# A change to a kernel

A Trainium2 kernel in raw Bass. Each change is traced through the code before it is run; then its result is given, and at the end why.

## The inputs

From the reference program:

~~~python
kernel_name = 'mk_xattn_ffn_d4_seqx_r4_22c72f'
~~~

The reference program's inputs, by name, type and shape:

~~~text
x: float32 [8, 256, 256]
ctx_768: float32 [8, 256, 192]
mask_BxS2_bf1: bool [8, 256]
L0_xattn_Wq: float32 [256, 256]
L0_xattn_Wk: float32 [192, 256]
L0_xattn_Wv: float32 [192, 256]
L0_xattn_Wo: float32 [256, 256]
L0_ffn_Wr: float32 [256, 8]
L0_ffn_W1: float32 [8, 256, 1024]
L0_ffn_W2: float32 [8, 1024, 256]
L1_xattn_Wv: float32 [128, 256]
L1_xattn_bv: float32 [128]
L1_xattn_Wt: float32 [128, 192]
L1_xattn_bt: float32 [128]
L1_ffn_wqkv: float32 [2, 256, 1536]
L1_ffn_q_scale: float32 [2, 64]
L1_ffn_k_scale: float32 [2, 64]
L1_ffn_wo: float32 [2, 512, 256]
L1_ffn_ln_g: float32 [2, 256]
L1_ffn_ln_b: float32 [2, 256]
L1_ffn_w1: float32 [2, 256, 1364]
L1_ffn_b1: float32 [2, 1364]
L1_ffn_w2: float32 [2, 682, 256]
L1_ffn_b2: float32 [2, 256]
L2_xattn_Wq: float32 [256, 256]
L2_xattn_bq: float32 [256]
L2_xattn_Wk: float32 [192, 256]
L2_xattn_bk: float32 [256]
L2_xattn_Wv: float32 [192, 256]
L2_xattn_bv: float32 [256]
L2_xattn_Wo: float32 [256, 256]
L2_xattn_bo: float32 [256]
L2_xattn_scale: float32 [1]
L2_ffn_Wg: float32 [256, 8]
L2_ffn_W1: float32 [8, 256, 1024]
L2_ffn_b1: float32 [8, 1024]
L2_ffn_W2: float32 [8, 1024, 256]
L2_ffn_b2: float32 [8, 256]
L2_ffn_Ws1: float32 [256, 1024]
L2_ffn_bs1: float32 [1024]
L2_ffn_Ws2: float32 [1024, 256]
L2_ffn_bs2: float32 [256]
L3_xattn_Wq: float32 [256, 256]
L3_xattn_Wk: float32 [192, 256]
L3_xattn_Wv: float32 [192, 256]
L3_xattn_Wo: float32 [256, 256]
L3_xattn_bo: float32 [256]
L3_ffn_router_weight: float32 [16, 256]
L3_ffn_router_bias: float32 [16]
L3_ffn_w_gate: float32 [16, 128, 256]
L3_ffn_w_up: float32 [16, 128, 256]
L3_ffn_w_down: float32 [16, 256, 128]
~~~

## The kernel

This version passes the check below. Parts that the changes do not touch are left out, as marked.

~~~python
from contextlib import ExitStack
import numpy as np
import concourse.bass as bass
from concourse import mybir
F32 = mybir.dt.float32
BF16 = mybir.dt.bfloat16
F32R = mybir.dt.float32r
U8, U32, I32 = mybir.dt.uint8, mybir.dt.uint32, mybir.dt.int32
ALU = mybir.AluOpType
ACT = mybir.ActivationFunctionType
AX_X = mybir.AxisListType.X
ds = bass.ds
P = 128
B, S, D = 8, 256, 256
T = B * S
NT = T // P
KD = D // P
DC = 192
KC = [P, DC - P]
GROUP = 512
NG = T // GROUP
TPG = GROUP // P
# ... lines 23 to 25 left out
E, FF = 8, 1024
FC = FF // P
CAP = int(1.25 * T / E)
SLOT_ROWS = -(-(2 * T // P + E - 1) // 8) * 8 * P
E3, I3, NGRP3, TOPG3, TOPK3, SCALED3 = 16, 128, 4, 2, 4, 2.5
HSIM = 128
DEPTH, LH, LD, WIN = 2, 8, 64, 128
INNER = LH * LD
HID = int(D * 4 * 2 / 3)
HC_FF = -(-HID // P)
HPAD = HC_FF * P
QK_SCALE = 8.0
SIGNALS = """dve_step dve_pair pool_step variance powered normed turned xT_put kept mask_step ctx_staged qk_proj
qk_put v_proj v_put scored max_put max_turned q_topped scored_T exped weighed summed o_normed o_turned o_put y_done
y_added logits logitsT_put shifted chosen counted h_done h_put gated expert_used squared sq_summed rooted z_staged
# ... lines 41 to 51 stand in the diff
        self.sem, self.base = sem, base
    def __call__(self, n):
        return self.sem, self.base + n
    def spent(self, n):
        self.base += n
# ... lines 57 to 69 left out
        self.nc, self.ctx, self.dram, self.counts, self.tensors = nc, ctx, dram, {}, 0
# ... lines 71 to 74 left out
        self.xT = self.sb("xn_T", [P, KD, T])
        self.xn = self.sb("xn_tok", [P, NT, D])
        self.ctxT = self.sb("ctx_T", [P, 2, T])
        self.eye = self.sb("eye", [P, 3 * P])
        self.ident = self.eye[:, P:2 * P]
# ... lines 80 to 82 left out
        self.zero = self.sb("zero", [P, 1, D])
        self.ps = ctx.enter_context(nc.psum_tensor("ps", [P, 8, 512], F32))
    def sb(self, name, shape, dt=F32, ctx=None):
        self.tensors += 1
        return (ctx or self.ctx).enter_context(self.nc.sbuf_tensor(f"{name}_{self.tensors}", shape, dt))
    def sig(self, name):
        return self.counts[name]
    def keep_busy(self, n, bank, wide=3):
        for _ in range(n):
            self.nc.tensor.matmul(self.ps[:, bank, 0:wide * P], self.ones[:],
                                  self.ones[:].unsqueeze(1).to_broadcast([P, wide, P]), start=True, stop=True)
# ... lines 94 to 101 left out
        def _(dve):
            raise_signals(dve, 0)
        @block.tensor
        def _(pe):
            raise_signals(pe, 1)
        @block.scalar
        def _(act):
            raise_signals(act, 2)
        @block.gpsimd
        def _(pool):
            raise_signals(pool, 3)
            nc.gpsimd.memset(c.ones[:], 1.0).then_inc(set_up.sem, 1)
            nc.gpsimd.memset(c.half[:, 0], 0.5).then_inc(set_up.sem, 1)
            nc.gpsimd.memset(c.half[:, 1], -0.5).then_inc(set_up.sem, 1)
            nc.gpsimd.memset(c.zero[:], 0.0).then_inc(set_up.sem, 1)
            pool.sem_inc(set_up.sem, START)
            pool.wait_ge(*set_up(4))
# ... lines 119 to 123 left out
        def _(sp):
            sp.dma_start(c.dram["out"], c.x[:]).then_inc(stored.sem, 16)
            sp.wait_ge(*stored(16))
# ... lines 127 to 132 left out
class Moments:
# ... lines 134 to 137 left out
    def join(self, dve, step, at, means, squares, quarter, mean, total):
# ... lines 139 to 142 left out
        step.link(dve, nc.vector.tensor_tensor(square, q0, q1, ALU.add))
# ... lines 144 to 153 stand in the diff
        def sb(name, shape):
            return c.sb("ln_" + name, shape, ctx=ctx)
        rstd, var = sb("rstd", [P, NT]), sb("var", [P, NT])
        moments = Moments(c, sb, [P, NT])
        block = ctx.enter_context(nc.Block(no_gpsimd_drain=True))
# ... lines 159 to 174 left out
        def _(pool):
            for n, (lo, hi) in enumerate(NORM_GROUPS):
                pool.wait_ge(*variance(n + 1))
                nc.gpsimd.tensor_tensor(rstd[:, lo:hi], var[:, lo:hi], c.half[:, 1, lo:hi], ALU.pow
                                        ).then_inc(powered.sem, 1)
            pool.wait_ge(*powered(len(NORM_GROUPS)))
        if fetch:
            @block.sync
            def _(sp):
                fetch(sp)
# ... lines 185 to 191 stand in the diff
                    pe.wait_ge(*normed(t + 1))
                    for k in range(KD):
# ... lines 194 to 200 stand in the diff
                    act.wait_ge(*turned(t + 1))
                    nc.scalar.copy(c.xT[:, :, t * P:(t + 1) * P],
                                   c.ps[:, t % RING, 0:D].rearrange("p (k t) -> p k t", k=KD)).then_inc(put.sem, 1)
    stepped.spent(count[0])
    for sgn, n in ((variance, len(NORM_GROUPS)), (powered, len(NORM_GROUPS)), (normed, NT)):
        sgn.spent(n)
# ... lines 207 to 212 stand in the diff
    variance, powered = c.sig("variance"), c.sig("powered")
    raised, raised_put, first_set, first_made = c.sig("stats_raised"), c.sig("raised_put"), c.sig("first_set"), c.sig(
        "first_made")
    normed, turned, put = c.sig("normed"), c.sig("turned"), c.sig("xT_put")
    RING, H = 4, D // 2
    S_BANK, R_BANK, F_BANK = 5, 6, 5
    count = [0]
    with ctx:
        def sb(name, shape):
            return c.sb("sn_" + name, shape, ctx=ctx)
        half, var = sb("half", [P, 2, NT, 2]), sb("var", [P, NT])
        mr, up, first = sb("mr", [P, 2, NT]), sb("up", [P, 2, NT]), sb("first", [1, B])
        zn = sb("zn", [P, NT, D])
        by_half, by_row = Moments(c, lambda n, s: sb("h" + n, s), [P, NT, 2]), Moments(c, sb, [P, NT])
        block = ctx.enter_context(nc.Block(no_gpsimd_drain=True))
# ... lines 228 to 257 left out
        def _(pool):
            for n, (lo, hi) in enumerate(NORM_GROUPS):
                pool.wait_ge(*variance(n + 1))
                nc.gpsimd.tensor_tensor(mr[:, 1, lo:hi], var[:, lo:hi], c.half[:, 1, lo:hi], ALU.pow
                                        ).then_inc(powered.sem, 1)
            pool.wait_ge(*powered(len(NORM_GROUPS)))
        @block.sync
        def _(sp):
            fetch(sp)
# ... lines 267 to 315 left out
def xattn_phase(c, tag, masked=False, scale=0.25, biased=False, scale_in=False):
    nc, ctx, dram = c.nc, ExitStack(), c.dram
# ... lines 318 to 321 left out
    (loaded, mstep, k_proj, k_put, k_rest, q_proj, q_put, q_rest, stepped, variance, powered, normed, turned, x_put, v_proj, v_put, scored, max_put, max_turned, topped, scored_T, exped, weighed, o_put, o_turned, inverted, o_normed, on_turned, on_put, y_done, y_added, bias_added) = (
        c.sig(n) for n in names)
# ... lines 324 to 328 left out
    PAIRS, HALF, CH, HPCH, SLOTS = HEADS // 2, HEADS // 2, 4, 4, 8
# ... lines 330 to 338 left out
    with ctx:
        def sb(name, shape, dt=F32):
            return c.sb("xa_" + name, shape, dt, ctx)
# ... lines 342 to 354 left out
        ot, on, onT = sb("ot", [P, 2, CH, S]), sb("on", [P, 2, D]), sb("onT", [P, KD, S])
# ... lines 356 to 365 left out
        block = ctx.enter_context(nc.Block(no_gpsimd_drain=True))
        S_BANK, M_BANK, O_BANK, Y_BANK, W_BANK = 0, 3, 5, 6, 7
# ... lines 368 to 406 left out
                sp.dma_start(c.eye[:], dram["ident"]).then_inc(ident_in.sem, 16)
# ... lines 408 to 478 left out
                                 ).then_inc(c.sig("scratch_zeroed").sem, 16)
# ... lines 480 to 858 left out
            def add(b):
                dve.wait_ge(*y_done(b + 1))
                if biased:
                    dve.wait_ge(*bias_added(b + 1))
                xb = c.x[:, 2 * b:2 * b + 2].rearrange("p t d -> p (t d)")
                nc.vector.tensor_tensor(xb, xb, c.ps[:, Y_BANK], ALU.add).then_inc(y_added.sem, 1)
# ... lines 865 to 927 left out
    for par in range(2):
# ... lines 929 to 937 left out
def rank_rule(nc, dve, step, v, gt, eq, tri, rank):
    shape = [P, v.shape[1], v.shape[2], v.shape[2]]
    other, own = v.unsqueeze(2).to_broadcast(shape), v.unsqueeze(3).to_broadcast(shape)
    step.mark(nc.vector.tensor_tensor(gt, other, own, ALU.is_gt))
    step.link(dve, nc.vector.tensor_tensor(eq, other, own, ALU.is_equal))
# ... lines 943 to 970 stand in the diff
        m, s = sb("m", [P, NT]), sb("s", [P, NT])
        before, run = sb("before", [P, 2, NT, E]), sb("run", [P, NT, E])
        kept, spare, place = sb("kept", [P, NT]), sb("spare", [P, NT]), sb("place", [P, 2, NT])
        total, over = sb("total", [P, E]), sb("over", [P, E, NT - 1])
# ... lines 975 to 995 stand in the diff
            nc.tensor.matmul(c.ps[:, 7, NT * E:2 * NT * E], c.ones[:], flat, start=True, stop=True
                             ).then_inc(counted.sem, 1)
            if shared:
# ... lines 999 to 1007 stand in the diff
            if shared:
                shared.activate(act, 0)
        @block.vector
# ... lines 1011 to 1018 stand in the diff
                                    ).then_inc(shifted.sem, 1)
# ... lines 1020 to 1077 left out
                                                       s[:].unsqueeze(1).to_broadcast([P, 2, NT]), ALU.mult))
            if shared:
# ... lines 1080 to 1176 stand in the diff
    def rise(self, pe, g):
        nc, c = self.c.nc, self.c
        pe.wait_ge(*self.w_in(64))
        for f in range(FC):
            pe.wait_ge(*self.h_put(FC * g + max(f - 1, 0)))
# ... lines 1182 to 1184 left out
            ins.then_inc(self.h_done.sem, 1)
    def fall(self, pe, g):
# ... lines 1187 to 1189 left out
        for tt in range(TPG):
# ... lines 1191 to 1195 left out
            ins.then_inc(self.y_done.sem, 1)
    def activate(self, act, g):
        act.wait_ge(*self.w_in(64))
        for f in range(FC):
            act.wait_ge(*self.h_done(FC * g + f + 1))
            self.c.nc.scalar.activation(self.h[:, f], self.c.ps[:, f % 2, :], ACT.Silu, bias=self.b1[:, f:f + 1]
                                        ).then_inc(self.h_put.sem, 1)
    def add(self, dve, g):
        c = self.c
        for tt in range(TPG):
            dve.wait_ge(*self.y_done(TPG * g + tt + 1))
# ... lines 1207 to 1214 stand in the diff
        self.h_put.spent(FC * NG)
        self.y_done.spent(TPG * NG)
        self.y_added.spent(TPG * NG)
def expert_phases(c, tag):
    nc, ctx, first = c.nc, ExitStack(), tag == "L0f_"
    top = 1 if first else 2
# ... lines 1221 to 1229 stand in the diff
        firsts = c.sb("firsts", [1, E + 1], I32, ctx)
        passed = c.sb("passed", [P, NT], ctx=ctx) if first else None
        w1 = c.sb("ex_w1", [P, 2, KD, FF], ctx=ctx)
        w2 = c.sb("ex_w2", [P, 2, FC, D], ctx=ctx)
# ... lines 1234 to 1255 stand in the diff
                    e = 2 * i + par
# ... lines 1257 to 1265 stand in the diff
                for sgn, n in signals:
                    eng.wait_ge(*sgn(used * n))
# ... lines 1268 to 1335 stand in the diff
                                                   ).then_inc(summed.sem, 1)
                dve.wait_ge(*summed(top * t + top))
# ... lines 1338 to 1352 stand in the diff
        back[par + 2].spent(16 * top * QUART)
    h_done.spent(FC * tiles)
# ... lines 1355 to 1360 left out
    n, per = E3, E3 // NGRP3
# ... lines 1362 to 1397 left out
        v, gt, eq = q.choice[:, at], q.gt[:, at], q.eq[:, at]
# ... lines 1399 to 1414 left out
class GroupedRouter:
    def __init__(self, c, ctx):
        def sb(name, shape):
            return c.sb("gr_" + name, shape, F32, ctx)
        n, per = E3, E3 // NGRP3
        self.wr, self.cw = sb("wr", [P, KD, n]), sb("cw", [P, NT, n])
        self.tri4, self.tri16, self.bias = sb("tri4", [P, per, per]), sb("tri16", [P, n, n]), sb("bias", [P, 1, n])
# ... lines 1422 to 1431 stand in the diff
    h_put, h_lead, h_rest = c.sig("h_put"), c.sig("h_lead_put"), c.sig("h_rest_put")
    y_done, y_added, joined = c.sig("y_done"), c.sig("y_added"), c.sig("x_joined")
    UP = KD * I3
    WE = 2 * UP + D
    LG_BANK, PARKED, FIRST_JOIN = 7, 3, 4
    count = [0]
    with ctx:
# ... lines 1439 to 1442 left out
        sg, h = (c.sb("ge_" + n, [P, 2, GROUP], ctx=ctx) for n in ("gate", "h"))
# ... lines 1444 to 1456 stand in the diff
                expert(e, e % 2, True, None)
# ... lines 1458 to 1471 left out
        def _(sp):
            with sp.Fori(0, E3 // 2 - 1) as i:
                for par in range(2):
                    e = 2 * i + par
                    sp.wait_ge(*w_rest(e + 1))
                    sp.dma_start(w[:, par], c.dram["L3f_w"][ds(e + 2, 1)].squeeze(0)).then_inc(w_in[par].sem, 16)
        @block.tensor
        def _(pe):
# ... lines 1480 to 1493 left out
            def expert(e, par, more, parks):
                for g in range(NG):
# ... lines 1496 to 1498 left out
                    pe.wait_ge(*y_added(n * TPG))
                    if isinstance(e, int) and e == 0 and g == 0:
                        pe.wait_ge(*scored(1))
                    for tt in range(TPG):
                        rows = slice(tt * P, (tt + 1) * P)
                        for a, (hp, wp) in enumerate(((hh, wh), (hl, wh), (hh, wl))):
# ... lines 1505 to 1512 stand in the diff
        def _(act):
# ... lines 1514 to 1522 stand in the diff
                    act.wait_ge(*y_done((e - 1) * NG * TPG))
                nc.scalar.copy(wh[:, par], w[:, par]).then_inc(w_lead.sem, 1)
            def gate(e, par, g):
                n = e * NG + g
                act.wait_ge(*h_done(n + 1))
                act.wait_ge(*h_put(n - 1))
# ... lines 1529 to 1534 left out
            def expert(e, par, more, parks):
                for g in range(NG):
# ... lines 1537 to 1540 left out
                    act.wait_ge(*h_put(n + 1))
                    act.wait_ge(*y_done(TPG * (n - 1)))
                    nc.scalar.copy(hh[:, g % 2], h[:, g % 2]).then_inc(h_lead.sem, 1)
                    if g == 1 and more:
# ... lines 1545 to 1560 stand in the diff
            def rest_x(g):
                cols = slice(g * GROUP, (g + 1) * GROUP)
# ... lines 1563 to 1583 left out
        def _(dve):
# ... lines 1585 to 1590 left out
            def expert(e, par, more, parks):
                if parked(e):
                    return
                for g in range(NG):
# ... lines 1595 to 1603 left out
                    for tt in range(TPG):
                        dve.wait_ge(*y_done(TPG * n + tt + 1))
                        t = g * TPG + tt
                        nc.vector.scalar_tensor_tensor(c.x[:, t], c.ps[:, 4 + tt, 0:D], q.cw[:, t, ds(e, 1)],
                                                       c.x[:, t], ALU.mult, ALU.add).then_inc(y_added.sem, 1)
                    if parks:
                        dve.wait_ge(*y_added((n + 1) * TPG))
                        t = n - (FIRST_JOIN if parks == (0, 1) else FIRST_JOIN + 4) * NG
                        xt = c.x[:, ds(t, 1)].squeeze(1)
                        for m, a in enumerate(parks):
                            if m:
                                dve.wait_ge(*joined(2 * t + m))
                            nc.vector.scalar_tensor_tensor(xt, park[a][:, ds(t, 1)].squeeze(1),
                                                           q.cw[:, ds(t, 1), a],
# ... lines 1618 to 1632 stand in the diff
    joined.spent(PARKED * NT)
# ... lines 1634 to 1641 left out
def similarity_phase(c):
    nc, ctx = c.nc, ExitStack()
    loaded, projected = c.sig("weights_in"), c.sig("qk_proj")
    squared, summed, rooted, inverted, spread = (c.sig(n) for n in ("squared", "sq_summed", "rooted", "inverted",
                                                                    "spread"))
    dotted, added, step_s = c.sig("y_done"), c.sig("y_added"), c.sig("dve_step")
# ... lines 1648 to 1650 left out
        def sb(name, shape):
            return c.sb("si_" + name, shape, F32, ctx)
# ... lines 1653 to 1659 left out
        norm_phase(c, fetch=fetch)
        block = ctx.enter_context(nc.Block(no_gpsimd_drain=True))
# ... lines 1662 to 1723 left out
        def _(pool):
            for s in range(B):
                pool.wait_ge(*inverted(s // H + 1))
                pool.wait_ge(*dotted(s - 1))
                for kt in range(2):
                    ins = nc.gpsimd.tensor_scalar(diag[:, s % 2, kt], c.ident, inv[:, s, 1, kt:kt + 1], None, ALU.mult)
                ins.then_inc(spread.sem, 1)
            pool.wait_ge(*spread(B))
# ... lines 1732 to 1763 left out
    nc, ctx, dram = c.nc, ExitStack(), c.dram
# ... lines 1765 to 1771 left out
        def sb(name, shape):
            return c.sb("lp_" + name, shape, F32, ctx)
# ... lines 1774 to 1778 left out
        block = ctx.enter_context(nc.Block(no_gpsimd_drain=True))
        SETUP = 6
        @block.sync
        def _(sp):
            sp.dma_start(gain[:], dram["L1f_gain"][d].partition_broadcast(P)).then_inc(loaded.sem, 16)
            sp.dma_start(rope[:], dram["rope"]).then_inc(loaded.sem, 16)
            fetch(sp)
# ... lines 1786 to 1943 left out
def local_weighing(c, d, z, zstats, qT, kT, v, wo, mask, w, w_in):
    nc, ctx, dram = c.nc, ExitStack(), c.dram
# ... lines 1946 to 1948 left out
     weighed, o_put, y_done, added) = (c.sig(n) for n in names)
    HC = INNER // P
    AHEAD = 4
    with ctx:
        def sb(name, shape, dt=F32):
            return c.sb("lw_" + name, shape, dt, ctx)
# ... lines 1955 to 1960 left out
        block = ctx.enter_context(nc.Block(no_gpsimd_drain=True))
# ... lines 1962 to 1968 left out
        def _(sp):
            sp.dma_start(w[:], dram["L1f_w1"][d]).then_inc(w_in.sem, 16)
# ... lines 1971 to 1995 left out
            def turn(i, h):
                pe.wait_ge(*p_normed(LH * i + h + 1))
                pe.wait_ge(*p_put(LH * i + h - 1))
                for n in range(3):
                    ins = nc.tensor.transpose(c.ps[:, 7 * (1 - h % 2), n * P:(n + 1) * P],
                                              pr[:, h % AHEAD, n * P:(n + 1) * P], c.ident[:])
                ins.then_inc(p_turned.sem, 1)
# ... lines 2003 to 2053 left out
            def put(i, h):
                act.wait_ge(*p_turned(LH * i + h + 1))
                act.wait_ge(*weighed(LH // 2 * i + h // 2))
                nc.scalar.copy(pT[:, h % 2], c.ps[:, 7 * (1 - h % 2), 0:3 * WIN]).then_inc(p_put.sem, 1)
# ... lines 2058 to 2149 left out
    nc, ctx, dram = c.nc, ExitStack(), c.dram
    loaded, affine_in, joined = c.sig("weights_in"), c.sig("affine_in"), c.sig("x_joined")
    h_done, gated, h_put = c.sig("h_done"), c.sig("gated"), c.sig("h_put")
    y_done, added = c.sig("y_done"), c.sig("y_added")
    with ctx:
        def sb(name, shape):
            return c.sb("lf_" + name, shape, F32, ctx)
        w2 = sb("w2", [P, HC_FF, D])
        b1, b2, affine = sb("b1", [P, 2, HC_FF]), sb("b2", [1, D]), sb("affine", [P, 2, KD])
# ... lines 2159 to 2171 left out
        block = ctx.enter_context(nc.Block(no_gpsimd_drain=True))
# ... lines 2173 to 2218 left out
            def lead_x(g):
                cols = slice(g * GROUP, (g + 1) * GROUP)
                nc.scalar.copy(xh[:, :, cols], c.xT[:, :, cols]).then_inc(x_lead.sem, 1)
# ... lines 2222 to 2292 left out
            def _(sp):
                sp.wait_ge(*w_rest(NH))
                sp.dma_start(w1[:], dram["L1f_wqkv"][d + 1]).then_inc(c.sig("local_weights_in").sem, 16)
# ... lines 2296 to 2311 left out
        w_in, zstats = c.sig("local_weights_in"), c.sb("lo_stats", [P, NT, 2, 2, 3], ctx=ctx)
        def fetch(sp):
            sp.dma_start(w[:], c.dram["L1f_wqkv"][0]).then_inc(w_in.sem, 16)
        norm_phase(c, transposed=False, fetch=fetch)
# ... lines 2316 to 2325 left out
    for tag, w1, w2 in (("L0f_", a["L0_ffn_W1"], a["L0_ffn_W2"]),
                        ("L2f_", a["L2_ffn_W1"], a["L2_ffn_W2"])):
# ... lines 2328 to 2342 left out
    w1 = np.zeros((DEPTH, D, 2, HPAD), f4)
# ... lines 2344 to 2348 left out
    b1 = a["L1_ffn_b1"].reshape(DEPTH, 2, HID)
# ... lines 2350 to 2387 left out
def _chunked(a, rows=P):
# ... lines 2389 to 2416 left out
    arrays, dram = {}, {}
    for name, a in _layouts(inputs).items():
        arrays[f"in_{name}_dram"] = a
        dram[name] = nc.dram_tensor(f"in_{name}_dram", a.shape, _mybir.dt.from_np(a.dtype), kind="ExternalInput").ap()
    out = nc.dram_tensor("out_0_dram", (B, S, D), _mybir.dt.float32, kind="ExternalOutput").ap()
    dram["out"] = out.rearrange("b (t p) d -> p (b t) d", p=P)
    for name, rows in (("rows_in", SLOT_ROWS + T), ("rows_out", SLOT_ROWS)):
        dram[name] = nc.dram_tensor(name, (rows, D), _mybir.dt.float32, kind="Internal").ap()
    for name in ("x_keys", "x_queries"):
        dram[name] = nc.dram_tensor(name, (B, 2 * D, S), _mybir.dt.float32, kind="Internal").ap()
# ... lines 2427 to 2430 left out
~~~

## The check

Each version is built for the chip and then run in the instruction-level simulator with its race detector on. The run must end, and the outputs must be finite and agree with the reference within bounds. A version can fail by a data race, a semaphore race, a deadlock, NaN or inf, wrong values, a read of memory that it has not written, or a refusal by the build. The simulator fills memory that was never written with NaN and refuses most reads of bytes that still belong to an earlier tile.

## Change 1, to the kernel above

~~~diff
--- before.py
+++ after.py
@@ -41,11 +41,11 @@
 h_turned qkv_done lengthed q_rotated k_rotated qk_turned max_negated p_turned p_put inverted set_up
 q_rest_put k_rest_put spread y_put q_staged v_staged p_normed x_lead_put
 x_rest_put w_lead_put w_rest_put h_lead_put h_rest_put k_proj k_put q_proj q_put consts_set any_key mask_rows_set wq_scaled on_turned on_put bias_added halves_joined halves_shifted stats_raised raised_put first_set
-first_made x_joined""".split()
+first_made x_joined sh_h_done sh_h_put sh_y_done sh_y_added""".split()
 DMA_SIGNALS = """loaded weights_in even_expert_in odd_expert_in shifted_in stored shared_in
 rows_sent scratch_zeroed even_part_in odd_part_in tile_stored quarter0_back quarter1_back quarter2_back
 quarter3_back output_weights_in local_weights_in affine_in keys_sent queries_sent rows_set key_weights_in query_weights_in mask_in first_context_in context_in first_x_in x_in ident_in first_keys_in second_keys_in third_keys_in even_queries_in odd_queries_in lower_max_in
-upper_max_in lower_max_sent upper_max_sent""".split()
+upper_max_in lower_max_sent upper_max_sent router_in tile_in""".split()
 START = 8
 class Signal:
     def __init__(self, sem, base):
@@ -144,10 +144,11 @@
         step.mark(nc.vector.tensor_scalar(mean, both, 0.5, None, ALU.mult))
         step.link(dve, nc.vector.scalar_tensor_tensor(scaled, diff, float(quarter), diff, ALU.mult, ALU.mult))
         return nc.vector.tensor_tensor(total, scaled, square, ALU.add)
-def norm_phase(c, transposed=True, fetch=None):
+def norm_phase(c, transposed=True, fetch=None, router=None):
     nc, ctx = c.nc, ExitStack()
     stepped, variance, powered = c.sig("dve_step"), c.sig("variance"), c.sig("powered")
     normed, turned, put = c.sig("normed"), c.sig("turned"), c.sig("xT_put")
+    logits, router_in = c.sig("logits"), c.sig("router_in")
     RING = 4
     count = [0]
     with ctx:
@@ -185,7 +186,15 @@
         if transposed:
             @block.tensor
             def _(pe):
-                c.keep_busy(1, 7)
+                def find_logits(t):
+                    wr, n, bank = router
+                    pe.wait_ge(*put(t + 1))
+                    for k in range(KD):
+                        ins = nc.tensor.matmul(c.ps[:, bank, t * n:(t + 1) * n], c.xT[:, k, t * P:(t + 1) * P], wr[:, k],
+                                               start=(k == 0), stop=(k == KD - 1))
+                    if t == NT - 1:
+                        ins.then_inc(logits.sem, 1)
+                c.keep_busy(1, 5)
                 for t in range(NT):
                     if t >= RING:
                         pe.wait_ge(*put(t - RING + 1))
@@ -194,7 +203,15 @@
                         ins = nc.tensor.transpose(c.ps[:, t % RING, k * P:(k + 1) * P], c.xn[:, t, k * P:(k + 1) * P],
                                                   c.ident[:])
                     ins.then_inc(turned.sem, 1)
-                    c.keep_busy(1, 7, 1)
+                    if not router:
+                        c.keep_busy(1, 5, 1)
+                        continue
+                    if t == 1:
+                        pe.wait_ge(*router_in(16))
+                    if t:
+                        find_logits(t - 1)
+                if router:
+                    find_logits(NT - 1)
             @block.scalar
             def _(act):
                 for t in range(NT):
@@ -207,6 +224,8 @@
     if transposed:
         turned.spent(NT)
         put.spent(NT)
+    if router:
+        router_in.spent(16)
 def shifted_norm_phase(c, z, zstats, w_in, affine, fetch):
     nc, ctx = c.nc, ExitStack()
     stepped, halves, shifted = c.sig("dve_step"), c.sig("halves_joined"), c.sig("halves_shifted")
@@ -943,28 +962,14 @@
     step.link(dve, nc.vector.tensor_tensor(eq, eq, tri.unsqueeze(1).to_broadcast(shape), ALU.mult))
     step.link(dve, nc.vector.tensor_tensor(gt, gt, eq, ALU.add))
     step.link(dve, nc.vector.tensor_reduce(rank, gt, AX_X, ALU.add))
-def logits_on_pe(c, pe, wr, lgT, n, made, copied, lg_bank=2):
-    nc = c.nc
-    for g in range(NG):
-        if g >= 2:
-            pe.wait_ge(*copied(g - 1))
-        for k in range(KD):
-            ins = nc.tensor.matmul(c.ps[0:n, g % 2, :], wr[:, k], c.xT[:, k, g * GROUP:(g + 1) * GROUP],
-                                   start=(k == 0), stop=(k == KD - 1))
-        ins.then_inc(made.sem, 1)
-    pe.wait_ge(*copied(NG))
-    for t in range(NT):
-        ins = nc.tensor.transpose(c.ps[:, lg_bank, t * n:(t + 1) * n], lgT[0:n, t * P:(t + 1) * P],
-                                  c.ident[0:n, 0:n])
-    ins.then_inc(made.sem, 1)
-def softmax_router(c, tag, top, weights, slots, rows_back, firsts, passed=None, shared=None):
+def softmax_router(c, tag, top, weights, slots, rows_back, firsts, prefetch, passed=None, shared=None):
     nc, ctx = c.nc, ExitStack()
-    loaded, made, copied, step_s = c.sig("weights_in"), c.sig("logits"), c.sig("logitsT_put"), c.sig("dve_step")
+    loaded, made, step_s = c.sig("weights_in"), c.sig("logits"), c.sig("dve_step")
     shifted, exped, chosen, counted = c.sig("shifted"), c.sig("exped"), c.sig("chosen"), c.sig("counted")
     with ctx:
         def sb(name, shape):
             return c.sb("ro_" + name, shape, F32, ctx)
-        wr, lgT, tri = sb("wr", [P, KD, E]), sb("lgT", [P, T]), sb("tri", [P, E, E])
+        wr, tri = sb("wr", [P, KD, E]), sb("tri", [P, E, E])
         upto, edges, own_row = sb("upto", [P, P]), sb("edges", [P, NT - 1]), sb("own_row", [P, NT])
         v, pr, hot = sb("v", [P, NT, E]), sb("pr", [P, NT, E]), sb("hot", [P, 2, NT, E])
         gt, eq, rank = sb("gt", [P, NT, E, E]), sb("eq", [P, NT, E, E]), sb("rank", [P, NT, E])
@@ -975,21 +980,21 @@
         n_tiles, first, less = sb("n_tiles", [P, E]), sb("first", [P, E]), sb("less", [P, E, E])
         count = [0]
         def fetch(sp):
-            sp.dma_start(wr[:], c.dram[tag + "wr"]).then_inc(loaded.sem, 16)
+            sp.dma_start(wr[:], c.dram[tag + "wr"]).then_inc(c.sig("router_in").sem, 16)
             sp.dma_start(upto[:], c.dram["upto"]).then_inc(loaded.sem, 16)
             sp.dma_start(own_row[:], c.dram["own_row"]).then_inc(loaded.sem, 16)
             for dst, name in ((tri, "tri8"), (edges, "tile_edges")):
                 sp.dma_start(dst[:], c.dram[name].partition_broadcast(P)).then_inc(loaded.sem, 16)
             if shared:
                 shared.fetch(sp)
-        norm_phase(c, fetch=fetch)
+            prefetch(sp)
+        norm_phase(c, fetch=fetch, router=(wr[:], E, 6))
         block = ctx.enter_context(nc.Block(no_gpsimd_drain=True))
         @block.tensor
         def _(pe):
-            pe.wait_ge(*loaded(80))
-            logits_on_pe(c, pe, wr, lgT, E, made, copied, lg_bank=6)
             if shared:
                 shared.rise(pe, 0)
+            pe.wait_ge(*loaded(64))
             pe.wait_ge(*chosen(1))
             flat = hot[:, top - 1].rearrange("p t e -> p (t e)")
             nc.tensor.matmul(c.ps[:, 7, 0:NT * E], upto[:], flat, start=True, stop=True)
@@ -999,9 +1004,6 @@
                 shared.fall(pe, 0)
         @block.scalar
         def _(act):
-            for g in range(NG):
-                act.wait_ge(*made(g + 1))
-                nc.scalar.copy(lgT[0:E, g * GROUP:(g + 1) * GROUP], c.ps[0:E, g % 2, :]).then_inc(copied.sem, 1)
             act.wait_ge(*shifted(1))
             nc.scalar.activation(pr[:].rearrange("p t e -> p (t e)"), v[:].rearrange("p t e -> p (t e)"),
                                  ACT.Exp).then_inc(exped.sem, 1)
@@ -1011,8 +1013,8 @@
         def _(dve):
             step = Steps(step_s)
             per_token = [P, NT, E]
-            dve.wait_ge(*made(NG + 1))
-            dve.wait_ge(*loaded(80))
+            dve.wait_ge(*made(1))
+            dve.wait_ge(*loaded(64))
             lg = c.ps[:, 6, 0:NT * E].rearrange("p (t e) -> p t e", e=E)
             step.link(dve, nc.vector.tensor_reduce(m[:], lg, AX_X, ALU.max))
             nc.vector.tensor_tensor(v[:], lg, m[:].unsqueeze(2).to_broadcast(per_token), ALU.subtract
@@ -1080,97 +1082,20 @@
                 shared.add(dve, 0)
             count[0] = step.n
     step_s.spent(count[0])
-    loaded.spent(80)
-    made.spent(NG + 1)
-    copied.spent(NG)
+    loaded.spent(64)
+    made.spent(1)
     for sgn in (shifted, exped, chosen, counted):
         sgn.spent(1)
 def tile_count(top):
     return top * T // P + E - 1
-def dispatch_phase(c, tag, top, slots, passed, xgT, load, shared=None):
-    nc, ctx = c.nc, ExitStack()
-    PART = 4
-    parts = -(-tile_count(top) // PART)
-    assert parts % 2 == 0
-    sent, zeroed, in_par = c.sig("rows_sent"), c.sig("scratch_zeroed"), [c.sig("even_part_in"), c.sig("odd_part_in")]
-    turned, put, passing = c.sig("turned"), c.sig("xT_put"), c.sig("dve_step")
-    with ctx:
-        xg = c.sb("di_rows", [P, 2, PART, D], ctx=ctx)
-        block = ctx.enter_context(nc.Block(no_gpsimd_drain=True))
-        @block.gpsimd
-        def _(pool):
-            pool.wait_ge(*zeroed(16 * B))
-            for t in range(NT):
-                for n in range(top):
-                    nc.gpsimd.indirect_dma_start(c.dram["rows_in"], bass.IndirectOffsetOnAxis(slots[:, n, t:t + 1], 0),
-                                                 c.xn[:, t], None).then_inc(sent.sem, 16)
-            pool.wait_ge(*sent(16 * top * NT))
-        @block.sync
-        def _(sp):
-            load(sp, 1, 1)
-            if not shared:
-                load(sp, 0, 0)
-            sp.wait_ge(*sent(16 * top * NT))
-            rows = c.dram["rows_in"][0:parts * PART * P].rearrange("(a p) d -> p a d", p=P)
-            with sp.Fori(0, parts // 2) as i:
-                for s in range(2):
-                    sp.wait_ge(*turned(2 * i + s - 1))
-                    sp.dma_start(xg[:, s], rows[:, ds((2 * i + s) * PART, PART)]).then_inc(in_par[s].sem, 16)
-            if shared:
-                shared.finish(sp)
-                load(sp, 0, 0)
-        @block.tensor
-        def _(pe):
-            if shared:
-                with pe.Fori(1, NG) as g:
-                    shared.rise(pe, g)
-                    shared.fall(pe, g)
-            with pe.Fori(0, parts // 2) as i:
-                for s in range(2):
-                    pe.wait_ge(*in_par[s](16 * i + 16))
-                    pe.wait_ge(*put(2 * i + s - 1))
-                    for a in range(PART):
-                        for k in range(KD):
-                            ins = nc.tensor.transpose(c.ps[:, 6 * s + a // 2, (a % 2 * KD + k) * P:(a % 2 * KD + k + 1) * P],
-                                                      xg[:, s, a, k * P:(k + 1) * P], c.ident[:])
-                    ins.then_inc(turned.sem, 1)
-        @block.scalar
-        def _(act):
-            if shared:
-                with act.Fori(1, NG) as g:
-                    shared.activate(act, g)
-            with act.Fori(0, parts // 2) as i:
-                for s in range(2):
-                    act.wait_ge(*turned(2 * i + s + 1))
-                    nc.scalar.copy(xgT[:, ds((2 * i + s) * PART, PART)].rearrange("p a k t -> p (a k t)"),
-                                   c.ps[:, 6 * s:6 * s + 2].rearrange("p b n -> p (b n)")).then_inc(put.sem, 1)
-        @block.vector
-        def _(dve):
-            if shared:
-                with dve.Fori(1, NG) as g:
-                    shared.add(dve, g)
-            else:
-                with dve.Fori(0, NT) as t:
-                    xt = c.x[:, ds(t, 1)].squeeze(1)
-                    nc.vector.scalar_tensor_tensor(xt, c.xn[:, ds(t, 1)].squeeze(1), passed[:, ds(t, 1)], xt, ALU.mult,
-                                                   ALU.add).then_inc(passing.sem, 1)
-    sent.spent(16 * top * NT)
-    turned.spent(parts)
-    put.spent(parts)
-    for par in range(2):
-        in_par[par].spent(16 * (parts // 2))
-    if shared:
-        shared.spent()
-    else:
-        passing.spent(NT)
 class SharedExpert:
     def __init__(self, c, ctx, w1, w2, b1):
         self.c, self.w1, self.w2, self.b1 = c, w1, w2, b1
         self.b2 = c.sb("sh_b2", [1, D], ctx=ctx)
         self.h = c.sb("sh_h", [P, FC, GROUP], ctx=ctx)
         self.w_in = c.sig("shared_in")
-        self.h_done, self.h_put, self.y_done, self.y_added = (c.sig(n) for n in ("h_done", "h_put", "y_done",
-                                                                                "y_added"))
+        self.h_done, self.h_put, self.y_done, self.y_added = (c.sig("sh_" + n) for n in ("h_done", "h_put", "y_done",
+                                                                                        "y_added"))
     def fetch(self, sp):
         for dst, name in ((self.w1, "w1s"), (self.w2, "w2s"), (self.b1, "b1s"), (self.b2[:], "b2s")):
             sp.dma_start(dst, self.c.dram["L2f_" + name]).then_inc(self.w_in.sem, 16)
@@ -1207,8 +1132,8 @@
             xt = c.x[:, ds(g * TPG + tt, 1)].squeeze(1)
             c.nc.vector.scalar_tensor_tensor(xt, c.ps[:, 2 + tt, 0:D], 0.1, xt, ALU.mult, ALU.add
                                              ).then_inc(self.y_added.sem, 1)
-    def finish(self, sp):
-        sp.wait_ge(*self.y_done(TPG * NG))
+    def finish(self, eng):
+        eng.wait_ge(*self.y_added(TPG * NG))
     def spent(self):
         self.w_in.spent(64)
         self.h_done.spent(FC * NG)
@@ -1221,9 +1146,12 @@
     tiles = tile_count(top)
     loads = 2 if first else 4
     QUART = NT // 4
+    TURN_BANK, Y_BANK = 6, 4
     w_in, h_done, h_put = [c.sig("even_expert_in"), c.sig("odd_expert_in")], c.sig("h_done"), c.sig("h_put")
     y_done, y_put, summed = c.sig("y_done"), c.sig("y_put"), c.sig("y_added")
     out_stored, back = c.sig("tile_stored"), [c.sig(f"quarter{q}_back") for q in range(4)]
+    sent, zeroed, tile_in = c.sig("rows_sent"), c.sig("scratch_zeroed"), c.sig("tile_in")
+    turned, put, passing = c.sig("turned"), c.sig("xT_put"), c.sig("dve_step")
     with ctx:
         weights = c.sb("weights", [P, top, NT], ctx=ctx)
         slots, rows_back = (c.sb(n, [P, top, NT], U32, ctx) for n in ("slots", "rows_back"))
@@ -1234,22 +1162,28 @@
         b1 = c.sb("ex_b1", [P, 2, FC], ctx=ctx)
         b2 = c.sb("ex_b2", [P, 2, D], ctx=ctx)
         shared = None if first else SharedExpert(c, ctx, w1[:, 0], w2[:, 0], b1[:, 0])
-        softmax_router(c, tag, top, weights, slots, rows_back, firsts, passed, shared)
-        xgT = c.sb("ex_tiles", [P, tiles + 1, KD, P], ctx=ctx)
-        def load(sp, e, par):
-            parts = [(w1[:, par], "w1"), (w2[:, par], "w2")]
-            parts += [] if first else [(b1[:, par], "b1")]
+        def held(e_par):
+            return e_par if first else 1 - e_par
+        def load(sp, e, buf):
+            parts = [(w1[:, buf], "w1"), (w2[:, buf], "w2")]
+            parts += [] if first else [(b1[:, buf], "b1")]
             for dst, name in parts:
-                sp.dma_start(dst, c.dram[tag + name][ds(e, 1)].squeeze(0)).then_inc(w_in[par].sem, 16)
+                sp.dma_start(dst, c.dram[tag + name][ds(e, 1)].squeeze(0)).then_inc(w_in[buf].sem, 16)
             if not first:
-                sp.dma_start(b2[:, par], c.dram[tag + "b2"][ds(e, 1)].squeeze(0).partition_broadcast(P)
-                             ).then_inc(w_in[par].sem, 16)
-        dispatch_phase(c, tag, top, slots, passed, xgT, load, shared)
-        h = c.sb("ex_h", [P, FC, P], ctx=ctx)
+                sp.dma_start(b2[:, buf], c.dram[tag + "b2"][ds(e, 1)].squeeze(0).partition_broadcast(P)
+                             ).then_inc(w_in[buf].sem, 16)
+        def prefetch(sp):
+            load(sp, 0, held(0))
+            if first:
+                load(sp, 1, held(1))
+        softmax_router(c, tag, top, weights, slots, rows_back, firsts, prefetch, passed, shared)
+        rows = c.sb("ex_rows", [P, tiles, D], ctx=ctx)
+        stage, xT, h = (c.sb("ex_" + n, s, ctx=ctx) for n, s in (("stage", [P, D]), ("xT", [P, KD, P]),
+                                                               ("h", [P, FC, P])))
         block = ctx.enter_context(nc.Block(no_gpsimd_drain=True))
-        out_rows = c.dram["rows_out"].rearrange("(a p) d -> p a d", p=P)
+        in_rows, out_rows = (c.dram[n].rearrange("(a p) d -> p a d", p=P) for n in ("rows_in", "rows_out"))
         def tile_of(n):
-            return xgT[:, ds(n, 1)].squeeze(1)
+            return rows[:, ds(n, 1)].squeeze(1)
         def experts(eng, body, after=None, pairs=(0, E // 2)):
             with eng.Fori(*pairs) as i:
                 for par in range(2):
@@ -1257,9 +1191,9 @@
                     lo = eng.value_load(firsts[0:1, ds(e, 1)], min_val=0, max_val=tiles)
                     hi = eng.value_load(firsts[0:1, ds(e + 1, 1)], min_val=0, max_val=tiles)
                     with eng.Fori(lo, hi) as n:
-                        body(n, par, i)
+                        body(n, held(par), i)
                     if after:
-                        after(e, par)
+                        after(e, held(par))
         def for_spare_tiles(eng, signals):
             used = eng.value_load(firsts[0:1, E:E + 1], min_val=0, max_val=tiles)
             with eng.Fori(used, tiles):
@@ -1268,68 +1202,103 @@
                     eng.sem_inc(sgn.sem, n)
         @block.sync
         def _(sp):
-            def store(n, par, pair, spare=False):
+            def store(n, buf, pair, spare=False):
                 if not spare:
                     sp.wait_ge(*y_put(n + 1))
-                sp.dma_start(out_rows[:, ds(n, 1)].squeeze(1), tile_of(n).rearrange("p k t -> p (k t)")
-                             ).then_inc(out_stored.sem, 16)
-            def load_next(e, par):
-                load(sp, e + 2, par)
+                sp.dma_start(out_rows[:, ds(n, 1)].squeeze(1), tile_of(n)).then_inc(out_stored.sem, 16)
+            def load_next(e, buf):
+                load(sp, e + 2, buf)
+            if shared:
+                shared.finish(sp)
+                load(sp, 1, held(1))
             experts(sp, store, load_next, (0, E // 2 - 1))
             experts(sp, store, None, (E // 2 - 1, E // 2))
             with sp.Fori(sp.value_load(firsts[0:1, E:E + 1], min_val=0, max_val=tiles), tiles) as n:
                 store(n, 0, 0, spare=True)
         @block.tensor
         def _(pe):
-            def ffn(n, par, pair):
-                pe.wait_ge(*w_in[par](pair * 16 * loads + 16 * loads))
+            def turn(n):
+                pe.wait_ge(*tile_in(16 * n + 16))
+                for k in range(KD):
+                    ins = nc.tensor.transpose(c.ps[:, TURN_BANK, k * P:(k + 1) * P], stage[:, k * P:(k + 1) * P],
+                                              c.ident[:])
+                ins.then_inc(turned.sem, 1)
+            def ffn(n, buf, pair):
+                pe.wait_ge(*w_in[buf](pair * 16 * loads + 16 * loads))
+                pe.wait_ge(*put(n + 1))
                 for f in range(FC):
                     if f >= 4:
                         pe.wait_ge(*h_put(FC * n + f - 3))
                     for k in range(KD):
-                        ins = nc.tensor.matmul(c.ps[:, f % 4, 0:P], w1[:, par, k, f * P:(f + 1) * P],
-                                               tile_of(n)[:, k], start=(k == 0), stop=(k == KD - 1))
+                        ins = nc.tensor.matmul(c.ps[:, f % 4, 0:P], w1[:, buf, k, f * P:(f + 1) * P], xT[:, k],
+                                               start=(k == 0), stop=(k == KD - 1))
                     ins.then_inc(h_done.sem, 1)
+                turn(n + 1)
                 pe.wait_ge(*y_put(n))
                 for f in range(FC):
                     pe.wait_ge(*h_put(FC * n + f + 1))
-                    ins = nc.tensor.matmul(c.ps[:, 4, 0:D], h[:, f], w2[:, par, f], start=(f == 0),
+                    ins = nc.tensor.matmul(c.ps[:, Y_BANK, 0:D], h[:, f], w2[:, buf, f], start=(f == 0),
                                            stop=(f == FC - 1))
                 ins.then_inc(y_done.sem, 1)
+            if shared:
+                with pe.Fori(1, NG) as g:
+                    shared.rise(pe, g)
+                    shared.fall(pe, g)
+            turn(0)
+            if shared:
+                shared.finish(pe)
             experts(pe, ffn)
-            for_spare_tiles(pe, [(h_done, FC), (y_done, 1)])
+            for_spare_tiles(pe, [(h_done, FC), (y_done, 1), (turned, 1)])
             pe.wait_ge(*back[2](16 * top * QUART))
             c.keep_busy(8, 0)
         @block.scalar
         def _(act):
-            def activate(n, par, pair):
+            def put_tile(n):
+                act.wait_ge(*turned(n + 1))
+                nc.scalar.copy(xT[:].rearrange("p k t -> p (k t)"), c.ps[:, TURN_BANK, 0:D]).then_inc(put.sem, 1)
+            def activate(n, buf, pair):
                 for f in range(FC):
                     if not first and f == 0:
-                        act.wait_ge(*w_in[par](pair * 16 * loads + 16 * loads))
+                        act.wait_ge(*w_in[buf](pair * 16 * loads + 16 * loads))
                     act.wait_ge(*h_done(FC * n + f + 1))
                     nc.scalar.activation(h[:, f], c.ps[:, f % 4, 0:P], ACT.Relu if first else ACT.Silu,
-                                         bias=0.0 if first else b1[:, par, f:f + 1]).then_inc(h_put.sem, 1)
+                                         bias=0.0 if first else b1[:, buf, f:f + 1]).then_inc(h_put.sem, 1)
+                put_tile(n + 1)
+            if shared:
+                with act.Fori(1, NG) as g:
+                    shared.activate(act, g)
+            put_tile(0)
             experts(act, activate)
-            for_spare_tiles(act, [(h_put, FC)])
+            for_spare_tiles(act, [(h_put, FC), (put, 1)])
         @block.vector
         def _(dve):
-            def put_out(n, par, pair):
-                y = tile_of(n).rearrange("p k t -> p (k t)")
+            def put_out(n, buf, pair):
                 if not first:
-                    dve.wait_ge(*w_in[par](pair * 16 * loads + 16 * loads))
+                    dve.wait_ge(*w_in[buf](pair * 16 * loads + 16 * loads))
                 dve.wait_ge(*y_done(n + 1))
                 if first:
-                    nc.vector.tensor_copy(y, c.ps[:, 4, 0:D]).then_inc(y_put.sem, 1)
+                    nc.vector.tensor_copy(tile_of(n), c.ps[:, Y_BANK, 0:D]).then_inc(y_put.sem, 1)
                 else:
-                    nc.vector.tensor_tensor(y, c.ps[:, 4, 0:D], b2[:, par], ALU.add).then_inc(y_put.sem, 1)
+                    nc.vector.tensor_tensor(tile_of(n), c.ps[:, Y_BANK, 0:D], b2[:, buf], ALU.add
+                                            ).then_inc(y_put.sem, 1)
+            if shared:
+                with dve.Fori(1, NG) as g:
+                    shared.add(dve, g)
+            else:
+                with dve.Fori(0, NT) as t:
+                    xt = c.x[:, ds(t, 1)].squeeze(1)
+                    nc.vector.scalar_tensor_tensor(xt, c.xn[:, ds(t, 1)].squeeze(1), passed[:, ds(t, 1)], xt, ALU.mult,
+                                                   ALU.add).then_inc(passing.sem, 1)
             experts(dve, put_out)
             for_spare_tiles(dve, [(y_put, 1)])
+            if first:
+                dve.wait_ge(*passing(NT))
             for t in range(NT):
                 if t % QUART == 0:
                     dve.wait_ge(*back[t // QUART](16 * top * QUART))
                 xt = c.x[:, t]
                 for n in range(top):
-                    got = xgT[:, t].rearrange("p k t -> p (k t)") if n else c.xn[:, t]
+                    got = rows[:, t] if n else c.xn[:, t]
                     if n:
                         dve.wait_ge(*summed(top * t + n))
                     nc.vector.scalar_tensor_tensor(xt, got, weights[:, n, t:t + 1], xt, ALU.mult, ALU.add
@@ -1338,15 +1307,33 @@
                 tile_stats(c, t)
         @block.gpsimd
         def _(pool):
+            pool.wait_ge(*zeroed(16 * B))
+            for t in range(NT):
+                for n in range(top):
+                    nc.gpsimd.indirect_dma_start(c.dram["rows_in"], bass.IndirectOffsetOnAxis(slots[:, n, t:t + 1], 0),
+                                                 c.xn[:, t], None).then_inc(sent.sem, 16)
+            pool.wait_ge(*sent(16 * top * NT))
+            with pool.Fori(0, tiles + 1) as n:
+                pool.wait_ge(*turned(n))
+                pool.dma_start(stage[:], in_rows[:, ds(n, 1)].squeeze(1)).then_inc(tile_in.sem, 16)
+            pool.wait_ge(*tile_in(16 * (tiles + 1)))
             pool.wait_ge(*out_stored(16 * tiles))
             for t in range(NT):
                 for n in range(top):
-                    got = xgT[:, t].rearrange("p k t -> p (k t)") if n else c.xn[:, t]
+                    got = rows[:, t] if n else c.xn[:, t]
                     nc.gpsimd.indirect_dma_start(got, None, c.dram["rows_out"][0:tiles * P],
                                                  bass.IndirectOffsetOnAxis(rows_back[:, n, t:t + 1], 0)
                                                  ).then_inc(back[t // QUART].sem, 16)
             for q in range(4):
                 pool.wait_ge(*back[q](16 * top * QUART))
+    sent.spent(16 * top * NT)
+    tile_in.spent(16 * (tiles + 1))
+    turned.spent(tiles + 1)
+    put.spent(tiles + 1)
+    if shared:
+        shared.spent()
+    else:
+        passing.spent(NT)
     for par in range(2):
         w_in[par].spent(16 * loads * (E // 2))
         back[par].spent(16 * top * QUART)
@@ -1422,10 +1409,9 @@
         self.score, self.choice, self.hot = (sb(m, [P, NT, n]) for m in ("score", "choice", "hot"))
         self.gt, self.eq, self.rank = sb("gt", [P, NT, n, n]), sb("eq", [P, NT, n, n]), sb("rank", [P, NT, n])
         self.gs, self.grank, self.s = sb("gs", [P, NT, NGRP3]), sb("grank", [P, NT, NGRP3]), sb("s", [P, NT])
-        self.lgT = self.gt[:].rearrange("p t a b -> p (t a b)")[:, 0:T]
 def grouped_layer(c):
     nc, ctx = c.nc, ExitStack()
-    loaded, made, copied, step_s = c.sig("weights_in"), c.sig("logits"), c.sig("logitsT_put"), c.sig("dve_step")
+    loaded, made, step_s = c.sig("weights_in"), c.sig("logits"), c.sig("dve_step")
     scored, lead_put, rest_put = c.sig("exped"), c.sig("x_lead_put"), c.sig("x_rest_put")
     w_in = [c.sig("even_expert_in"), c.sig("odd_expert_in")]
     w_lead, w_rest, h_done, gated = c.sig("w_lead_put"), c.sig("w_rest_put"), c.sig("h_done"), c.sig("gated")
@@ -1444,13 +1430,13 @@
         hh, hl = (c.sb("ge_" + n, [P, 2, GROUP], F32R, ctx) for n in ("hh", "hl"))
         park = [c.xn, c.ctxT[:].rearrange("p a (b d) -> p (a b) d", d=D), c.sb("ge_park", [P, NT, D], ctx=ctx)]
         def fetch(sp):
-            sp.dma_start(q.wr[:], c.dram["L3f_wr"]).then_inc(loaded.sem, 16)
+            sp.dma_start(q.wr[:], c.dram["L3f_wr"]).then_inc(c.sig("router_in").sem, 16)
             sp.dma_start(w[:, 0], c.dram["L3f_w"][0]).then_inc(w_in[0].sem, 16)
             sp.dma_start(q.bias[:], c.dram["L3f_bias"].partition_broadcast(P)).then_inc(loaded.sem, 16)
             sp.dma_start(q.tri4[:], c.dram["tri4"].partition_broadcast(P)).then_inc(loaded.sem, 16)
             sp.dma_start(q.tri16[:], c.dram["tri16"].partition_broadcast(P)).then_inc(loaded.sem, 16)
             sp.dma_start(w[:, 1], c.dram["L3f_w"][1]).then_inc(w_in[1].sem, 16)
-        norm_phase(c, fetch=fetch)
+        norm_phase(c, fetch=fetch, router=(q.wr[:], E3, LG_BANK))
         block = ctx.enter_context(nc.Block(no_gpsimd_drain=True))
         def experts(eng, expert):
             for e in range(FIRST_JOIN):
@@ -1505,8 +1491,6 @@
                             ins = nc.tensor.matmul(c.ps[:, 4 + tt, 0:D], hp[:, g % 2, rows], wp[:, par, 2 * UP:WE],
                                                    start=(a == 0), stop=(a == 2))
                         ins.then_inc(y_done.sem, 1)
-            pe.wait_ge(*loaded(64))
-            logits_on_pe(c, pe, q.wr, q.lgT, E3, made, copied, lg_bank=LG_BANK)
             rise(0, 0, 0)
             experts(pe, expert)
         @block.scalar
@@ -1514,9 +1498,6 @@
             def lead_x(g):
                 nc.scalar.copy(xh[:, :, g * GROUP:(g + 1) * GROUP], c.xT[:, :, g * GROUP:(g + 1) * GROUP]
                                ).then_inc(lead_put.sem, 1)
-            def copy_logits(g):
-                act.wait_ge(*made(g + 1))
-                nc.scalar.copy(q.lgT[0:E3, g * GROUP:(g + 1) * GROUP], c.ps[0:E3, g % 2, :]).then_inc(copied.sem, 1)
             def lead(e, par, pair):
                 act.wait_ge(*w_in[par](16 * pair + 16))
                 if not (isinstance(e, int) and e == 0):
@@ -1545,16 +1526,11 @@
                         lead(e + 1, 1 - par, (e + 1 - (1 - par)) // 2)
             lead_x(0)
             lead(0, 0, 0)
-            copy_logits(0)
-            copy_logits(1)
-            lead_x(1)
-            copy_logits(2)
-            copy_logits(3)
-            act.wait_ge(*made(NG + 1))
+            act.wait_ge(*made(1))
             nc.scalar.activation(q.score[:].rearrange("p t e -> p (t e)"), c.ps[:, LG_BANK, 0:NT * E3], ACT.Sigmoid
                                  ).then_inc(scored.sem, 1)
-            lead_x(2)
-            lead_x(3)
+            for g in range(1, NG):
+                lead_x(g)
             experts(act, expert)
         @block.gpsimd
         def _(pool):
@@ -1618,15 +1594,14 @@
                                                            xt, ALU.mult, ALU.add).then_inc(joined.sem, 1)
             step = Steps(step_s)
             dve.wait_ge(*scored(1))
-            dve.wait_ge(*loaded(64))
+            dve.wait_ge(*loaded(48))
             route_groups(dve, nc, step, q, lambda n: multiply(n // NG, n // NG % 2, n % NG))
             count[0] = step.n
             multiply(PARKED, PARKED % 2, 0)
             experts(dve, expert)
     step_s.spent(count[0])
-    loaded.spent(64)
-    made.spent(NG + 1)
-    copied.spent(NG)
+    loaded.spent(48)
+    made.spent(1)
     scored.spent(1)
     lead_put.spent(NG)
     rest_put.spent(NG)
~~~

### Trace

1. The diff, in order.
- Signals: adds `sh_h_done`, `sh_h_put`, `sh_y_done`, `sh_y_added`, `router_in`, `tile_in`.
- `norm_phase`: a `router` argument; PE makes logits per token tile into bank 6 or 7; `keep_busy` moves from bank 7 to 5.
- `logits_on_pe` and `lgT` go; `loaded` counts become 64 and 48; `made` counts 1.
- `softmax_router`: calls `prefetch(sp)` inside the norm fetch.
- `dispatch_phase`, with its buffer `xg` and its block, goes.
- `SharedExpert`: own signals; `finish` waits for `y_added`.
- `expert_phases`: `held`; `rows` [P, tiles, D] replaces `xgT`; `stage`, `xT`; Pool scatters and reloads tiles; PE turns them in bank 6; ACT puts them in `xT`; DVE writes `rows`.
- `grouped_layer`: logits copies go, ACT order changes.

2. Logits. `lhsT = c.xT[:, k, t*P:(t+1)*P]` is [128, 128] and `wr[:, k]` is [128, n], so the output is 128 tokens by n at columns t*n. For n = 16 and t = 15 it ends at 256, inside one bank. At t = 1 PE waits `router_in(16)`, then `find_logits(0)` waits `put(1)`; the last call waits `put(16)`. Each pair of matmuls finishes before the next start clears the bank's bits, and the Trainium skill (PSUM page) says such a clear leaves data alone. The increment sits on the last matmul, and matmuls complete in program order. Closed.

3. Counts. The router fetch leaves `upto`, `own_row`, `tri8`, `tile_edges` on `loaded`: 4 * 16 = 64. The grouped one leaves bias, tri4, tri16: 48. `made` gets one increment. `router_in` is spent by 16 in `norm_phase`. All agree.

4. Weights. With `first`, `held` is the identity: experts 0 and 1 go to buffers 0 and 1. Otherwise expert 0 goes to buffer 1, and buffer 0 holds the shared weights. `shared.finish(sp)` waits `y_added(16)` before `load(sp, 1, 0)`, and y_added follows y_done, which follows the h_put reads. No overwrite is early.

5. The turn ring. Pool at n = 0 waits `turned(0)`, loads `stage`; PE `turn(0)` waits `tile_in(16)`, writes bank 6; ACT waits `turned(1)`, writes `xT`, raises put to 1. `ffn(0)` waits `put(1)`, runs the rise matmuls, then `turn(1)` waits `tile_in(32)`. Pool's load 1 waits `turned(1)`, already met. ACT's `put_tile(1)` waits `turned(2)`, which follows the rise reads of `xT`. In the middle the same holds, so neither `stage`, bank 6 nor `xT` is overwritten early.

6. Does the spare handling make a semaphore race? Real turns number used + 1. The PE loop takes h_done, y_done, turned in that order. `y_done(used)` is raised by matmuls after `turn(used)`, so that turn is complete before a false increment. The total is used + 1 + tiles - used = tiles + 1, matching `spent`. On ACT, `put(used)` may leave the last put in flight, but PE waits for at most `put(used)`. Pool's last load, n = tiles, waits `turned(tiles)`, which is reached.

7. DRAM bounds. `tiles` is 23 for top 1 and 39 for top 2; loads reach index 23 or 39. The old parts loop also read 24 or 40 tiles, and `rows_in` has 40 * 128 + 2048 rows. In bounds.

8. `c.xn` is read by the passing loop and overwritten by the gather in one block now. The gather waits `out_stored(16 * tiles)`; real stores follow y_put, which DVE raises after its passing loop on its FIFO queue. DVE then waits `passing(NT)` before rereading `c.x`. Shared banks 2 to 5 against Y_BANK 4: PE runs `shared.finish(pe)` before the experts. Both close.

9. Who writes `rows` before each read? The only writer before the stores is `put_out`: `tensor_copy(tile_of(n), ...)` or the `tensor_tensor` form, run for n from 0 to used - 1. `stage` and `xT` hold the incoming tile; nothing copies it to `rows`. The stores are `store(n, buf, pair)` for used tiles, and after them `with sp.Fori(value_load(firsts[E]), tiles) as n: store(n, 0, 0, spare=True)`. With `spare`, no wait is taken and `sp.dma_start(out_rows[:, ds(n, 1)]..., tile_of(n))` reads `rows[:, n]`. Is something there? Formerly `xgT` was filled by ACT for all 24 or 40 tiles from `rows_in`, so spare entries held data. That fill went with `dispatch_phase`. The DVE spare loop only does `sem_inc` on y_put.

10. Is the spare loop entered? `firsts[E]` is the number of tiles used. For top 1, tokens total at most 2048 over 8 experts, with rounded-up counts summing typically near 20, and 23 only when nearly every expert has just a few rows in its last tile. So with used = 20 the loop reads rows 20, 21, 22, never written. For top 2 the bound is 39 against about 36. One of the two layers enters it with `used` below `tiles` almost surely.

11. What do those bytes hold? `rows` is allocated after the router context closes, so its bytes are either leftovers of released tensors or never written. The check refuses both kinds of read. A later gather might never use the spare rows, but the store itself reads them. The exact rows of dropped tokens are left out and do not decide this.

12. Grouped layer: ACT waits `made(1)`, reads bank 7, raises `scored`; PE raised `made` in the previous block, so there is no cycle. All `lead_x` calls still precede `experts`.

13. Weighing. The ring and semaphores close. The fault met first is the spare store in the L0 expert block, reading tiles of `rows` that nobody wrote; it occurs on every schedule when used < tiles. The forecast is a refused read of unwritten or stale SBUF. Doubt remains only over how strictly a plain DMA copy of such bytes is judged.

Verdict before the run: it reads memory that it has not written, or goes out of bounds (chance of passing: 17 in 100).

### Result

The version failed with a data race.

~~~text
RaceCondition: Single-core race (core 0)
WRITE(ex_stage_81) without proper synchronization with prior op WRITE(ex_stage_81) that updates tile_in to 336, but this WRITE only waited on tile_in >= 320. Both are SDMA packets (numbered per (queue, engine) ring, over the whole run, in the order their producers registered them): prior is packets on SWDGE queue 0 (qPoolDynamic) engines 0,1,2,3,4,5,6,7,8,9,10,11,12,13,14,15 (#36 on engine 0); current is packets on SWDGE queue 0 (qPoolDynamic) engines 0,1,2,3,4,5,6,7,8,9,10,11,12,13,14,15 (#37 on engine 0): same ring (engine 0), but no packet from #36 up to (not including) #37 carries DMB or W [cut]
Prior Instruction I-4469 :  PL DMACopy out=[dt.float32@ex_stage_81_set:[[256, 128], [1, 256]], R64[Pool_bcreg0_lo:Pool_bcreg0_hi]] in=[dt.float32@rows_in_set:R[Pool_tmp_4467][[256, 128], [1, 256]], R64[Pool_bcreg0_lo:Pool_bcreg0_hi]] queue=qPoolDynamic mode=Copy oob_is_err=True cce_op=AluOpType.bypass single_packet=False ant_dge_precooked=False  update:S[tile_in]+=16
Current Instruction I-4469 :  PL DMACopy out=[dt.float32@ex_stage_81_set:[[256, 128], [1, 256]], R64[Pool_bcreg0_lo:Pool_bcreg0_hi]] in=[dt.float32@rows_in_set:R[Pool_tmp_4467][[256, 128], [1, 256]], R64[Pool_bcreg0_lo:Pool_bcreg0_hi]] queue=qPoolDynamic mode=Copy oob_is_err=True cce_op=AluOpType.bypass single_packet=False ant_dge_precooked=False  update:S[tile_in]+=16
~~~

## Trying a fix

The prior write to `ex_stage_81` raises `tile_in` to 336, so with base 0 it is load 20. The current one, load 21, knows only `tile_in >= 320`. That fits `used` = 19: the last real `turn(19)` waits for 320 and raises `turned` to 20, which frees load 20. PE's spare loop then raises `turned` to 21 without waiting for 336, and `turned(21)` frees load 21. The added pair `(turned, 1)` set this off; step 6 checked only that Pool's waits are reached. Pool needs the previous load's landing; a wait in its own loop covers every spare tile. The same spare tiles have a second gap, found in step 9: `rows` is never written there, yet stored. `c.zero` supplies written bytes for those stores.

~~~diff
--- before.py
+++ after.py
@@ -1206,5 +1206,6 @@
                 if not spare:
                     sp.wait_ge(*y_put(n + 1))
-                sp.dma_start(out_rows[:, ds(n, 1)].squeeze(1), tile_of(n)).then_inc(out_stored.sem, 16)
+                sp.dma_start(out_rows[:, ds(n, 1)].squeeze(1), c.zero[:, 0] if spare else tile_of(n)
+                             ).then_inc(out_stored.sem, 16)
             def load_next(e, buf):
                 load(sp, e + 2, buf)
@@ -1315,4 +1316,5 @@
             pool.wait_ge(*sent(16 * top * NT))
             with pool.Fori(0, tiles + 1) as n:
+                pool.wait_ge(*tile_in(16 * n))
                 pool.wait_ge(*turned(n))
                 pool.dma_start(stage[:], in_rows[:, ds(n, 1)].squeeze(1)).then_inc(tile_in.sem, 16)
~~~

Load n now starts only after all 16n increments of `tile_in`, so two loads never write `stage` together, while `turned(n)` still guards PE's reads. The wait at n = 0 is met at once, and later ones need only earlier loads, so no cycle arises. No total changes. Spare stores read the zeros memset at set-up, with the same [P, D] shape. Doubts are the detector's view of the spare `turned` increments and faults in the later layers that this stop hid. Chance of passing: 72 in 100.

The patched version passed the check.

The pass bears out the race on `stage`; the patched version was not run on a chip. The Pool wait cures it: real loads already had that order through `turned(n)`, so it gives up only overlap between spare-tile reloads. A `tile_in` wait in PE's spare handling, before `turned` is raised, would also serve. No run tested the `c.zero` hunk alone, so its need is not proven. That `c.zero` stays zero rests on left-out lines.

## Why change 1 failed

The Trainium skill (DMA page) gives the rule: one queue does not order the writes of two DMAs, and only the full completion count proves landing. Before the change, PE truly turned every part that `dispatch_phase` loaded, so each `turned` count stood for a landed load.

On a chip the same two writes could overlap, but by the code no turn reads `stage` after tile 19. The final wait takes the full total before the block ends. This overlap alone would not harm the outputs.

The trace in hindsight. Steps 6 and 13 went wrong. Step 5 ran the ring for real tiles and wrote "In the middle the same holds", which is true of them but does not cover the tail. Step 6 found the false increments, yet for Pool it noted merely that `turned(tiles)` "is reached". Asking what `turned(used + 2)` proves would have settled it: `turn(used)` waits for `tile_in(16 * used + 16)`, while only `tile_in(16 * used + 32)` proves that load `used + 1` has landed. Step 13 then repeated that "The ring and semaphores close" and named the spare store as the fault met first; the run met the race on `stage` first.

Steps 9 to 11 named a second fault, the spare store of unwritten `rows`. The code supports it, but the run stopped elsewhere, and no run shows a refusal of that store. The patched version no longer has it: its spare stores read `c.zero[:, 0]`.

To carry over. When a loop tail raises a semaphore without doing the work, check every waiter on it, including a DMA that reuses one buffer: where a false increment frees such a DMA, a wait for the previous DMA's full completion count, either before the DMA or before the false increment, restores the order.
